# Latency pass over the first load, the MLP pipeline's ordering and waits, and the last residual add and store

A Trainium2 kernel in raw Bass, reviewed for correctness before it was run.

## The reference

~~~python
import numpy as np
import jax
import jax.numpy as jnp
def _softmax(x, axis=-1):
    return jax.nn.softmax(x, axis=axis)
def _gelu(x):
    return jax.nn.gelu(x, approximate=True)
def _silu(x):
    return jax.nn.silu(x)
def _sigmoid(x):
    return jax.nn.sigmoid(x)
def _layernorm(x, axis=-1, eps=1e-05):
    m = jnp.mean(x, axis=axis, keepdims=True)
    v = jnp.var(x, axis=axis, keepdims=True)
    return (x - m) / jnp.sqrt(v + eps)
def _scatter_add(tgt, idx, src, axis=0):
    return tgt.at[idx].add(src)
def _segment_sum(src, seg, n):
    return jax.ops.segment_sum(src, seg, n)
kernel_name = 'mk_sandwich_d1_jaxref_r8_2f93e9'
def setup_inputs(seed: int=0):
    np.random.seed(seed)
    _w = jnp.asarray
    def _L0_attn_setup():
        import math
        import jax, jax.numpy as jnp
        import numpy as np
        N_HEAD = 16
        key = jax.random.key(seed)
        k1, k2, k3, k4 = jax.random.split(key, 4)
        B, T, C, R = (4, 256, 128, 64)
        std = 0.02
        return {'hidden_states': jax.random.normal(k1, (B, T, C), dtype=jnp.float32), 'W_basis': jax.random.normal(k2, (R, C), dtype=jnp.float32) * std, 'W_v': jax.random.normal(k3, (C, C), dtype=jnp.float32) * std, 'b_v': jnp.zeros((C,), dtype=jnp.float32), 'W_o': jax.random.normal(k4, (C, C), dtype=jnp.float32) * std, 'b_o': jnp.zeros((C,), dtype=jnp.float32)}
    _L0_attn_in = _L0_attn_setup()
    def _L0_ffn_setup():
        import jax, jax.numpy as jnp
        import numpy as np
        D_IN, D_HID = (128, 512)
        def _ternary(key, shape):
            return jax.random.randint(key, shape, -1, 2).astype(jnp.float32)
        def _tlin(x, w, s):
            return jnp.einsum('bsi,oi->bso', x, w) * s
        key = jax.random.key(seed)
        ks = jax.random.split(key, 12)
        inv = lambda fan: 1.0 / np.sqrt(fan).astype(np.float32)
        return {'x': jax.random.normal(ks[0], (4, 256, D_IN), dtype=jnp.float32), 'w1_w': _ternary(ks[1], (D_HID, D_IN)), 'w1_s': jax.random.uniform(ks[2], (D_HID,), dtype=jnp.float32) * inv(D_IN), 'w2_w': _ternary(ks[3], (D_HID, D_IN)), 'w2_s': jax.random.uniform(ks[4], (D_HID,), dtype=jnp.float32) * inv(D_IN), 'h1_w': _ternary(ks[5], (D_HID, D_HID)), 'h1_s': jax.random.uniform(ks[6], (D_HID,), dtype=jnp.float32) * inv(D_HID), 'h2_w': _ternary(ks[7], (D_HID, D_HID)), 'h2_s': jax.random.uniform(ks[8], (D_HID,), dtype=jnp.float32) * inv(D_HID), 'w3_w': _ternary(ks[9], (D_IN, D_HID)), 'w3_s': jax.random.uniform(ks[10], (D_IN,), dtype=jnp.float32) * inv(D_HID)}
    _L0_ffn_in = _L0_ffn_setup()
    _d = {'L0_attn_hidden_states': _L0_attn_in['hidden_states'], 'L0_attn_W_basis': _L0_attn_in['W_basis'], 'L0_attn_W_v': _L0_attn_in['W_v'], 'L0_attn_b_v': _L0_attn_in['b_v'], 'L0_attn_W_o': _L0_attn_in['W_o'], 'L0_attn_b_o': _L0_attn_in['b_o'], 'L0_ffn_w1_w': _L0_ffn_in['w1_w'], 'L0_ffn_w1_s': _L0_ffn_in['w1_s'], 'L0_ffn_w2_w': _L0_ffn_in['w2_w'], 'L0_ffn_w2_s': _L0_ffn_in['w2_s'], 'L0_ffn_h1_w': _L0_ffn_in['h1_w'], 'L0_ffn_h1_s': _L0_ffn_in['h1_s'], 'L0_ffn_h2_w': _L0_ffn_in['h2_w'], 'L0_ffn_h2_s': _L0_ffn_in['h2_s'], 'L0_ffn_w3_w': _L0_ffn_in['w3_w'], 'L0_ffn_w3_s': _L0_ffn_in['w3_s']}
    _x0 = _d['L0_attn_hidden_states']
    _d['L0_attn_hidden_states'] = jax.random.normal(jax.random.fold_in(jax.random.key(seed), 1), (8, 1024, 128), dtype=_x0.dtype)
    del _x0
    return _d
def reference(L0_attn_hidden_states, L0_attn_W_basis, L0_attn_W_v, L0_attn_b_v, L0_attn_W_o, L0_attn_b_o, L0_ffn_w1_w, L0_ffn_w1_s, L0_ffn_w2_w, L0_ffn_w2_s, L0_ffn_h1_w, L0_ffn_h1_s, L0_ffn_h2_w, L0_ffn_h2_s, L0_ffn_w3_w, L0_ffn_w3_s):
    def _L0_attn_ref(hidden_states, W_basis, W_v, b_v, W_o, b_o):
        import math
        import jax, jax.numpy as jnp
        import numpy as np
        N_HEAD = 16
        B, T, C = hidden_states.shape
        nh = N_HEAD
        hd = C // nh
        R = W_basis.shape[0]
        latent = hidden_states @ W_basis.T
        v = hidden_states @ W_v.T + b_v
        v = v.reshape(B, T, nh, hd).transpose(0, 2, 1, 3)
        scores = jnp.einsum('bqr,bkr->bqk', latent, latent) * (1.0 / math.sqrt(R))
        causal = jnp.tril(jnp.ones((T, T), dtype=bool))
        scores = jnp.where(causal[None, :, :], scores, -jnp.inf)
        att = jax.nn.softmax(scores, axis=-1)
        y = jnp.einsum('bqk,bhkd->bhqd', att, v)
        y = y.transpose(0, 2, 1, 3).reshape(B, T, C)
        out = y @ W_o.T + b_o
        return out
    def _L0_ffn_ref(x, w1_w, w1_s, w2_w, w2_s, h1_w, h1_s, h2_w, h2_s, w3_w, w3_s):
        import jax, jax.numpy as jnp
        import numpy as np
        D_IN, D_HID = (128, 512)
        def _ternary(key, shape):
            return jax.random.randint(key, shape, -1, 2).astype(jnp.float32)
        def _tlin(x, w, s):
            return jnp.einsum('bsi,oi->bso', x, w) * s
        h = jax.nn.silu(_tlin(x, w1_w, w1_s)) * _tlin(x, w2_w, w2_s)
        h = jax.nn.gelu(_tlin(h, h1_w, h1_s), approximate=False)
        h = jax.nn.gelu(_tlin(h, h2_w, h2_s), approximate=False)
        return _tlin(h, w3_w, w3_s)
    x = L0_attn_hidden_states
    x = x + _layernorm(_L0_attn_ref(_layernorm(x, axis=-1), L0_attn_W_basis, L0_attn_W_v, L0_attn_b_v, L0_attn_W_o, L0_attn_b_o), axis=-1)
    x = x + _layernorm(_L0_ffn_ref(_layernorm(x, axis=-1), L0_ffn_w1_w, L0_ffn_w1_s, L0_ffn_w2_w, L0_ffn_w2_s, L0_ffn_h1_w, L0_ffn_h1_s, L0_ffn_h2_w, L0_ffn_h2_s, L0_ffn_w3_w, L0_ffn_w3_s), axis=-1)
    return x
_drawn_inputs = setup_inputs
def setup_inputs(seed=0):
    import zlib
    import numpy as np
    out = dict(_drawn_inputs(seed))
    spreads = {'L0_attn_b_v': (0.0, 0.1), 'L0_attn_b_o': (0.0, 0.1)}
    factors = {}
    for name, (base, spread) in spreads.items():
        noise = np.random.default_rng([zlib.crc32(name.encode()), seed]).standard_normal(out[name].shape)
        drawn = base * np.exp(spread * noise) if base else spread * noise
        out[name] = jnp.asarray(drawn.astype(out[name].dtype))
    for name, factor in factors.items():
        out[name] = (out[name] * factor).astype(out[name].dtype)
    return out
~~~

## The kernel before

This version passed the check below.

Parts that the change does not touch are left out, as marked.

~~~python
from contextlib import ExitStack
import concourse.bass as bass
from concourse import mybir
F32 = mybir.dt.float32
F32R = mybir.dt.float32r
BF16 = mybir.dt.bfloat16
I32 = mybir.dt.int32
U32 = mybir.dt.uint32
ALU = mybir.AluOpType
ACT = mybir.ActivationFunctionType
AX_X = mybir.AxisListType.X
P = 128
BANK = 512
EPS = 1e-5
NEG = -3.0e38
def layer_kernel(nc, x, w_basis_dup_t, w_v, w_o_t, b_v, b_o, w_mlp_t, s_mlp, s_down, out):
    T = x.shape[1]
    B = x.shape[0]
    C = x.shape[2]
    R = w_basis_dup_t.shape[1] // 2
    HID = w_mlp_t.shape[1]
    KC = HID // P
    NT = T // P
    HALVES = T // BANK
    G = B * T // BANK
    GT = BANK // P
    SCALE = float(R) ** -0.5
# ... lines 28 to 30 left out
    NCH = len(chunks)
# ... lines 32 to 36 left out
    NMX = len(max_chunks)
    W1, W2, WH1, WH2, W3 = 0, 1, 2, 2 + KC, 2 + 2 * KC
    WK = W3 + 1
    W_STEP = 3
    w_late = range(W_STEP * (B // 2 - 1), WK)
    assert w_mlp_t.shape[0] == WK * P and KC * C == HID
    with ExitStack() as ctx:
        def sb(name, shape, dt=F32, scope=ctx):
            return scope.enter_context(nc.sbuf_tensor(name, shape, dt))
        def sem(name):
            return ctx.enter_context(nc.semaphore(name))
# ... lines 48 to 77 left out
        with ExitStack() as one:
# ... lines 79 to 95 left out
            row_max = sb("row_max", [P, 2, NT], F32, one)
        with ExitStack() as two:
            gate = sb("gate", [P, 2, BANK], F32, two)
            h1_full = sb("h1_full", [P, KC, BANK], F32, two)
# ... lines 100 to 107 left out
            yt = sb("yt", [P, BANK], F32, two)
            y_ln = sb("y_ln", [P, GT, C], F32, two)
        with ExitStack() as one:
            ps = lambda name, shape: one.enter_context(nc.psum_tensor(name, shape, F32))
            ps_prep = ps("ps_prep", [P, 2, BANK])
            ps_max = ps("ps_max", [P, 2, BANK])
            ps_s = ps("ps_s", [P, 2, BANK])
            ps_o = ps("ps_o", [P, 2, BANK])
        with ExitStack() as two:
            ps = lambda name, shape: two.enter_context(nc.psum_tensor(name, shape, F32))
            ps_t = ps("ps_t", [P, GT, P])
            ps_y = ps("ps_y", [P, GT, P])
            ps_g = ps("ps_g", [P, 2, BANK])
            ps_u = ps("ps_u", [P, 2, BANK])
            ps_h = ps("ps_h", [P, 2, BANK])
        consts_ready = sem("consts_ready")
        w_attn_loaded = sem("w_attn_loaded")
        w_mlp_loaded = sem("w_mlp_loaded")
        s_loaded = sem("s_loaded")
        x_loaded = sem("x_loaded")
        out_stored = sem("out_stored")
        setup_pe = sem("setup_pe")
        setup_dve = sem("setup_dve")
        pool_step = sem("pool_step")
        w_hi_ready = sem("w_hi_ready")
        w_lo_ready = sem("w_lo_ready")
        flag_step = sem("flag_step")
        ln1_step = sem("ln1_step")
        ln1_var = sem("ln1_var")
        ln1_rstd = sem("ln1_rstd")
        ln1_ready = sem("ln1_ready")
        xn_ready = sem("xn_ready")
        xn_dve_ready = sem("xn_dve_ready")
        t_done = sem("t_done")
        xt_ready = sem("xt_ready")
# ... lines 143 to 160 left out
        o_ln_ready = sem("o_ln_ready")
        x1_ready = sem("x1_ready")
        both_step = sem("both_step")
        both_var = sem("both_var")
# ... lines 165 to 173 left out
        h1_hi_ready = sem("h1_hi_ready")
        h1_ready = sem("h1_ready")
        h2_done = sem("h2_done")
        h2_act = sem("h2_act")
        h2_hi_ready = sem("h2_hi_ready")
        h2_ready = sem("h2_ready")
        h3_done = sem("h3_done")
        h3_act = sem("h3_act")
        h3_hi_ready = sem("h3_hi_ready")
        h3_ready = sem("h3_ready")
        y_done = sem("y_done")
        yt_ready = sem("yt_ready")
        y_back = sem("y_back")
        y_ln_ready = sem("y_ln_ready")
        out_ready = sem("out_ready")
        class Steps:
            def __init__(self, eng, semaphore, base):
                self.eng, self.sem, self.value = eng, semaphore, base
            def then(self, ins):
                ins.then_inc(self.sem, 1)
                self.value = self.value + 1
                self.eng.wait_ge(self.sem, self.value)
        def aggregate(v, steps, stats, mean, var, d, eps):
            n = C // 2
            v.tensor_tensor(mean, stats[:, :, 1], stats[:, :, 4], ALU.add)
            steps.then(v.tensor_tensor(d, stats[:, :, 1], stats[:, :, 4], ALU.subtract))
            v.tensor_scalar(mean, mean, 0.5, None, ALU.mult)
            v.scalar_tensor_tensor(out=var, in0=stats[:, :, 2], scalar=2 * n * eps,
                                   in1=stats[:, :, 5], op0=ALU.add, op1=ALU.add)
            steps.then(v.scalar_tensor_tensor(out=d, in0=d, scalar=0.25, in1=d, op0=ALU.mult, op1=ALU.mult))
            return v.scalar_tensor_tensor(out=var, in0=var, scalar=0.5 / n, in1=d,
                                          op0=ALU.mult, op1=ALU.add)
        AGGREGATE_STEPS = 2
        x_cols, y_cols = slice(0, GT), slice(GT, 2 * GT)
        LN1_STEPS = 2 + AGGREGATE_STEPS
        POST_STEPS = 1 + AGGREGATE_STEPS + 1
        BOTH_STEPS = 1 + AGGREGATE_STEPS
        block = ctx.enter_context(nc.Block())
        @block.sync
        def _(sp):
            xr = x.rearrange("b (t p) c -> b p t c", p=P)
            def load_x(b, b_dram):
                sp.dma_start(x_sb[:, bass.ts(b, NT), :], xr[b_dram]).then_inc(x_loaded, 16)
            load_x(0, 0)
            for dst, src in ((w_basis[:], w_basis_dup_t), (w_v_sb[:], w_v), (w_o_sb[:], w_o_t),
                             (b_v_col[:], b_v), (b_o_bc[:], b_o.to_broadcast([P, C]))):
                sp.dma_start(dst, src).then_inc(w_attn_loaded, 16)
            for b in range(1, B):
                sp.wait_ge(x_loaded, 16 * b)
                load_x(b, b)
                if b == 2:
                    sp.dma_start(w_raw[:], w_mlp_t.rearrange("(k p) n -> p k n", p=P)).then_inc(w_mlp_loaded, 16)
            sp.dma_start(scales[:], s_mlp).then_inc(s_loaded, 16)
            sp.dma_start(s_down_col[:], s_down).then_inc(s_loaded, 16)
            outr = out.rearrange("b (h t p) c -> (b h) p t c", p=P, t=GT)
            with sp.Fori(0, G) as g:
                sp.wait_ge(out_ready, g + 1)
                sp.dma_start(outr[bass.ds(g, 1)].rearrange("g p t c -> (g p) t c"),
                             x_sb[:, bass.ts(g, GT), :]).then_inc(out_stored, 16)
            sp.wait_ge(out_stored, 16 * G)
        @block.gpsimd
        def _(pool):
            st = Steps(pool, pool_step, 0)
            st.then(pool.memset(ident[:], 0.0))
            st.then(pool.affine_select(out=ident[:], in_=ident[:], compare_op=ALU.not_equal, fill=1.0,
                                       base=0, pattern=[[-1, P]], channel_multiplier=1))
            st.then(pool.tensor_copy(ident_bf[:], ident[:]))
            st.then(pool.memset(mask_q[:], 0.0))
            st.then(pool.affine_select(out=mask_q[:], in_=mask_q[:], compare_op=ALU.is_ge, fill=NEG,
                                       base=0, pattern=[[-1, P]], channel_multiplier=1))
            st.then(pool.memset(mask_k[:], 0.0))
            st.then(pool.affine_select(out=mask_k[:], in_=mask_k[:], compare_op=ALU.is_ge, fill=NEG,
                                       base=0, pattern=[[1, P]], channel_multiplier=-1))
            st.then(pool.memset(ones[:], 1.0))
            for p in range(2):
# ... lines 249 to 251 left out
            def copy_hm(b, p):
                for h in range(HALVES):
                    s = slice(h * BANK, (h + 1) * BANK)
                    pool.wait_ge(hi_ready, HALVES * b + h + 1)
                    pool.tensor_tensor(lat_hm[p][0:R, s], lat_hh[p][0:R, s].bitcast(F32),
                                       ones[0:R, 0:1].to_broadcast([R, BANK]),
# ... lines 258 to 264 left out
            def add_x1(b):
                pool.wait_ge(o_ln_ready, b + 1)
                xs = x_sb[:, bass.ts(b, NT), :]
                pool.tensor_tensor(xs, xs, o_ln[:], ALU.add).then_inc(x1_ready, 1)
            def rstd_both(n, cols=slice(None)):
                pool.wait_ge(both_var, n + 1)
                pool.tensor_tensor(ln_rstd[:, cols], ln_var[:, cols], minus_half[:, cols],
                                   ALU.pow).then_inc(both_ready, 1)
            def lo_weights(k):
                pool.wait_ge(w_hi_ready, k + 1)
                w = bass.ds(k, 1)
                pool.tensor_tensor(w_lo[:, w], w_raw[:, w], w_hi[:, w].bitcast(F32),
                                   ALU.subtract).then_inc(w_lo_ready, 1)
# ... lines 278 to 281 left out
            def step(b, p, weights=(), first=False, last=False):
                if not first:
                    rstd_post(b - 1)
                copy_hm(b + 1, 1 - p)
                for k in weights:
                    lo_weights(k)
                if last:
                    rstd_both(0)
                else:
                    rstd1(b + 2)
                if not first:
                    add_x1(b - 1)
            step(0, 0, [0, 1], first=True)
            step(1, 1, [2])
            with pool.Fori(1, B // 2 - 1) as i:
                step(2 * i, 0, [W_STEP * i, W_STEP * i + 1])
                step(2 * i + 1, 1, [W_STEP * i + 2])
            step(B - 2, 0, w_late, last=True)
            rstd_post(B - 2)
            add_x1(B - 2)
            def add_y(g):
                pool.wait_ge(y_ln_ready, g + 1)
                xs = x_sb[:, bass.ts(g, GT), :]
                pool.tensor_tensor(xs, xs, y_ln[:], ALU.add).then_inc(out_ready, 1)
            rstd_both(1, x_cols)
            rstd_post(B - 1)
            rstd_both(2, x_cols)
            add_x1(B - 1)
            with pool.Fori(2, G - 2) as g:
                rstd_both(g + 1)
                add_y(g - 2)
            for g in range(G - 2, G + 2):
                rstd_both(g + 1, y_cols)
                add_y(g - 2)
        @block.scalar
        def _(act):
            def normalise(b, h, halves=1):
                if h == 0:
                    act.wait_ge(ln1_ready, b + 1)
                for t in half_tiles[h]:
                    ins = act.activation(xn[:, t, :], x_sb[:, bass.ds(b * NT + t, 1), :],
                                         ACT.Identity, bias=ln_bias[:, t:t + 1], scale=ln_rstd[:, t:t + 1])
                ins.then_inc(xn_ready, halves)
            def copy_xt(b):
                for h in range(HALVES):
                    act.wait_ge(t_done, HALVES * b + h + 1)
                    act.copy(xt[:, h * BANK:(h + 1) * BANK], ps_prep[:, h, :]).then_inc(xt_ready, 1)
            def round_lat(b, p, h):
                act.wait_ge(lat_done, HALVES * b + h + 1)
                act.copy(lat_hh[p][:, h * BANK:(h + 1) * BANK], ps_prep[:, h, :]).then_inc(hi_ready, 1)
            def exp(b, j):
# ... lines 333 to 341 left out
            def copy_max_row(b, p, bank):
                for h in range(HALVES):
                    act.wait_ge(max_row_done, HALVES * b + h + 1)
                    act.mul(lat_hm[p][R:R + 1, h * BANK:(h + 1) * BANK], bank[R:R + 1, h, :],
                            -1.0).then_inc(max_row_ready, 1)
            def hi_weights(k):
                act.wait_ge(w_mlp_loaded, 16)
                w = bass.ds(k, 1)
                act.copy(w_hi[:, w], w_raw[:, w]).then_inc(w_hi_ready, 1)
            def round_xt(g):
                act.wait_ge(t2_done, g + 1)
                act.copy(xt_hi[:, 0, :], ps_t[:].rearrange("p t c -> p (t c)")).then_inc(xt2_hi_ready, 1)
            def step(b, p, first=False, reuse=True, prep=True, norm=True, weights=()):
                if prep and not first:
                    copy_xt(b + 1)
                exp(b, 0)
                if prep and not first:
                    round_lat(b + 1, 1 - p, 0)
                exp(b, 1)
# ... lines 361 to 413 left out
            def gelu2(g, c):
                act.wait_ge(h2_done, KC * g + c + 1)
                if c >= 2:
                    act.wait_ge(h2_ready, KC * g + c - 1)
                act.activation(h2_full[:, c % 2, :], ps_h[:, c % 2, :], ACT.Gelu,
                               scale=scales[:, 2, c:c + 1]).then_inc(h2_act, 1)
            def hi_h2(g, c):
                act.wait_ge(h2_act, KC * g + c + 1)
                act.copy(h2_hi[:, c, :], h2_full[:, c % 2, :]).then_inc(h2_hi_ready, 1)
            def gelu3(g, c):
                act.wait_ge(h3_done, KC * g + c + 1)
                if c >= 2:
                    act.wait_ge(h3_ready, KC * g + c - 1)
# ... lines 427 to 433 left out
                act.activation(yt[:], ps_y[:].rearrange("p t n -> p (t n)"), ACT.Copy,
                               scale=s_down_col[:, 0:1]).then_inc(yt_ready, 1)
            def mlp_step(g, has_t=True, has_3=True, has_y=True, last_o=False):
                silu(g, 0)
                silu(g, 1)
                if last_o:
                    copy_o(B - 1, 1, NT - 3)
                if has_3:
                    hi_h2(g - 1, KC - 1)
                if has_y:
                    scale_y(g - 2)
                hi_h1(g, 0)
                silu(g, 2)
                hi_h1(g, 1)
                silu(g, 3)
                hi_h1(g, 2)
                if last_o:
                    copy_o(B - 1, 1, NT - 2)
                if has_3:
                    gelu3(g - 1, 0)
                hi_h1(g, 3)
                if last_o:
                    copy_o(B - 1, 1, NT - 1)
                if has_3:
                    gelu3(g - 1, 1)
                    hi_h3(g - 1, 0)
                if has_t:
                    round_xt(g + 1)
                if has_3:
                    hi_h3(g - 1, 1)
                    for c in range(2, KC):
                        gelu3(g - 1, c)
                        hi_h3(g - 1, c)
                for c in range(KC):
                    gelu2(g, c)
                    if c < KC - 1:
                        hi_h2(g, c)
            act.wait_ge(s_loaded, 32)
            mlp_step(0, has_3=False, has_y=False, last_o=True)
            mlp_step(1, has_y=False)
            with act.Fori(2, G - 1) as g:
                mlp_step(g)
            mlp_step(G - 1, has_t=False)
            hi_h2(G - 1, KC - 1)
            scale_y(G - 2)
            for c in range(KC):
                gelu3(G - 1, c)
                hi_h3(G - 1, c)
            scale_y(G - 1)
        @block.vector
        def _(v):
            def setup():
                v.wait_ge(w_attn_loaded, 80)
                v.tensor_copy(b_v_bc[:], b_v_col[:].to_broadcast([P, P])).then_inc(setup_dve, 1)
                v.wait_ge(setup_pe, 1)
                v.tensor_copy(w_vo[:], ps_prep[:, 0, 0:P]).then_inc(setup_dve, 1)
                v.wait_ge(setup_pe, 2)
                v.tensor_tensor(b_vo_bc[:], ps_prep[:, 1, 0:P], b_o_bc[:], ALU.add).then_inc(setup_dve, 1)
            def ln1_stats(b, half):
                if half == 0:
                    v.wait_ge(x_loaded, 16 * (b + 1))
                for t in half_tiles[half]:
                    ins = v.bn_stats(bn[:, t, :], x_sb[:, bass.ds(b * NT + t, 1), :])
                ins.then_inc(ln1_step, 1)
            def ln1_variance(b):
                v.wait_ge(ln1_step, LN1_STEPS * b + 2)
                aggregate(v, Steps(v, ln1_step, LN1_STEPS * b + 2), bn[:], ln_mean[:], ln_var[:],
                          ln_t[:], EPS).then_inc(ln1_var, 1)
            def ln1_scale(b):
                v.wait_ge(ln1_rstd, b + 1)
                v.scalar_tensor_tensor(out=ln_bias[:], in0=ln_mean[:], scalar=-1.0, in1=ln_rstd[:],
                                       op0=ALU.mult, op1=ALU.mult).then_inc(ln1_ready, 1)
            def lo_lat(b, p):
                for h in range(HALVES):
                    s = slice(h * BANK, (h + 1) * BANK)
                    v.wait_ge(hi_ready, HALVES * b + h + 1)
                    v.tensor_copy(lat_hl[p][0:R, s], lat_hh[p][0:R, s])
                    v.tensor_tensor(lat_hl[p][R:P, s], ps_prep[R:P, h, :],
# ... lines 512 to 514 left out
            def bias_values(b, p, h):
                v.wait_ge(val_done, HALVES * b + h + 1)
                n = BANK // P
                v.tensor_tensor(values[p][:, h * n:(h + 1) * n, 0:C],
                                ps_prep[:, h, :].rearrange("p (t c) -> p t c", c=C),
                                b_vo_bc[:].unsqueeze(1).to_broadcast([P, n, C]),
                                ALU.add).then_inc(val_ready, 1)
            def take_max(b, n):
                t, k, width = max_chunks[n]
# ... lines 524 to 536 left out
            def post_variance(b, p, ins):
# ... lines 538 to 542 left out
                st.then(aggregate(v, st, post_bn[:], post_mean[:], post_v[:], post_t[:], 0.0))
                v.tensor_tensor(post_v[:], post_v[:], post_r2[:], ALU.add).then_inc(post_var, 1)
            def post_normalise(b, p, tiles):
                for t in tiles:
# ... lines 547 to 550 left out
            def prep_step(b, p, first=False, last=False):
# ... lines 552 to 584 left out
                post_stats(b, p, range(5, NT - 2))
            def x1_stats(g, first):
                for t in range(GT):
                    ins = v.bn_stats(bn[:, first + t, :], x_sb[:, bass.ds(g * GT + t, 1), :])
                return ins
            def both_variance(n, ins, cols=slice(None)):
                st = Steps(v, both_step, BOTH_STEPS * n)
                st.then(ins)
# ... lines 593 to 605 left out
            def gate_h1(g, c):
                v.wait_ge(gate_ready, KC * g + c + 1)
                v.wait_ge(u_done, KC * g + c + 1)
                v.scalar_tensor_tensor(out=h1_full[:, c, :], in0=ps_u[:, c % 2, :],
                                       scalar=scales[:, 1, c:c + 1], in1=gate[:, c % 2, :],
                                       op0=ALU.mult, op1=ALU.mult).then_inc(gated, 1)
            def lo_h1(g, c):
                v.wait_ge(h1_hi_ready, KC * g + c + 1)
                v.tensor_tensor(h1_lo[:, c, :], h1_full[:, c, :], h1_hi[:, c, :].bitcast(F32),
                                ALU.subtract).then_inc(h1_ready, 1)
            def lo_h2(g, c):
                v.wait_ge(h2_hi_ready, KC * g + c + 1)
                v.tensor_tensor(h2_lo[:, c, :], h2_full[:, c % 2, :], h2_hi[:, c, :].bitcast(F32),
                                ALU.subtract).then_inc(h2_ready, 1)
            def lo_h3(g, c):
                v.wait_ge(h3_hi_ready, KC * g + c + 1)
                v.tensor_tensor(h3_lo[:, c, :], h3_full[:, c % 2, :], h3_hi[:, c, :].bitcast(F32),
                                ALU.subtract).then_inc(h3_ready, 1)
            def y_stats(g):
                v.wait_ge(y_back, g + 1)
                for t in range(GT):
                    ins = v.bn_stats(bn[:, GT + t, :], ps_y[:, t, :])
                return ins
            def normalise_y(g, first=False):
                if not first:
                    v.wait_ge(out_ready, g)
                for t in range(GT):
                    a = GT + t
                    ins = v.tensor_scalar(y_ln[:, t, :], ps_y[:, t, :], ln_mean[:, a:a + 1],
                                          ln_rstd[:, a:a + 1], ALU.subtract, ALU.mult)
                ins.then_inc(y_ln_ready, 1)
            def mlp_step(g, has_x=True, has_t=True, has_3=True, has_y=True, first_y=False,
                         wait_x1=False, post=()):
                gate_h1(g, 0)
                gate_h1(g, 1)
                if has_3:
                    lo_h2(g - 1, KC - 1)
                lo_h1(g, 0)
                gate_h1(g, 2)
                lo_h1(g, 1)
                gate_h1(g, 3)
                if has_3 and has_x:
                    if wait_x1:
                        v.wait_ge(x1_ready, B)
                    ins = x1_stats(g + 2, 0)
                lo_h1(g, 2)
                if has_y:
                    ins = y_stats(g - 2)
                if not has_3:
                    lo_h1(g, 3)
                    ins = x1_stats(g + 2, 0)
                cols = slice(None) if has_x and has_y else x_cols if has_x else y_cols
                both_variance(g + 1, ins, cols)
                if has_3:
                    lo_h1(g, 3)
                    lo_h3(g - 1, 0)
                if has_t:
                    lo_xt(g + 1)
                if has_3:
                    lo_h3(g - 1, 1)
                v.wait_ge(both_ready, g + 2)
                if has_y:
                    normalise_y(g - 2, first_y)
                if has_3:
                    lo_h3(g - 1, 2)
                if has_x:
                    normalise_x1(g + 2)
                if has_3:
                    lo_h3(g - 1, 3)
                for c in range(KC - 1):
                    lo_h2(g, c)
                    if c < len(post):
                        post[c]()
            ln1_stats(0, 0)
            ln1_stats(0, 1)
            ln1_variance(0)
            setup()
            ln1_scale(0)
            for t in half_tiles[1]:
                ins = v.tensor_scalar(xn[:, t, :], x_sb[:, t, :], ln_mean[:, t:t + 1],
                                      ln_rstd[:, t:t + 1], ALU.subtract, ALU.mult)
            ins.then_inc(xn_dve_ready, 1)
            v.wait_ge(xn_ready, HALVES)
            ln1_stats(1, 0)
            ln1_stats(1, 1)
            ln1_variance(1)
            lo_lat(0, 0)
            for n in range(NMX):
                take_max(0, n)
                if n == 0:
# ... lines 696 to 700 left out
            join_max(0)
            prep_step(0, 0, first=True)
            prep_step(1, 1)
            with v.Fori(1, B // 2 - 1) as i:
                for p in range(2):
                    prep_step(2 * i + p, p)
            prep_step(B - 2, 0, last=True)
            post_variance(B - 2, 0, post_stats(B - 2, 0, range(NT - 2, NT)))
            v.wait_ge(both_ready, 1)
# ... lines 710 to 713 left out
            v.wait_ge(flag_step, 2)
            v.tensor_scalar(lo_flag[:], ps_prep[0:1, 1, 0:1], 0.0, None,
                            ALU.is_gt).then_inc(flag_step, 1)
            lo_xt(0)
            normalise_x1(1, GT)
            v.wait_ge(post_ready, B - 1)
            post_normalise(B - 2, 0, range(NT))
            v.wait_ge(s_loaded, 32)
            last = B - 1
            mlp_step(0, has_3=False, has_y=False,
                     post=[lambda: post_stats(last, 1, half_tiles[0]),
                           lambda: post_variance(last, 1, post_stats(last, 1, half_tiles[1]))])
            v.wait_ge(post_ready, B)
            mlp_step(1, has_y=False, post=[lambda: post_normalise(last, 1, half_tiles[0]),
                                           lambda: post_normalise(last, 1, half_tiles[1])])
            mlp_step(2, first_y=True, wait_x1=True)
            with v.Fori(3, G - 2) as g:
                mlp_step(g)
            mlp_step(G - 2, has_x=False)
            mlp_step(G - 1, has_x=False, has_t=False)
            lo_h2(G - 1, KC - 1)
            both_variance(G + 1, y_stats(G - 2), y_cols)
            lo_h3(G - 1, 0)
            lo_h3(G - 1, 1)
            v.wait_ge(both_ready, G + 2)
            normalise_y(G - 2)
            lo_h3(G - 1, 2)
            lo_h3(G - 1, 3)
            both_variance(G + 2, y_stats(G - 1), y_cols)
            v.wait_ge(both_ready, G + 3)
            normalise_y(G - 1)
        @block.tensor
        def _(pe):
            pe.wait_ge(consts_ready, 1)
            pe.wait_ge(w_attn_loaded, 80)
            pe.matmul(ps_prep[:, 0, 0:P], w_v_sb[:], w_o_sb[:], start=True, stop=True).then_inc(setup_pe, 1)
            pe.wait_ge(setup_dve, 1)
            pe.matmul(ps_prep[:, 1, 0:P], b_v_bc[:], w_o_sb[:], start=True, stop=True).then_inc(setup_pe, 1)
            pe.wait_ge(setup_dve, 3)
            def transpose_x(b, h):
                pe.wait_ge(xn_ready, HALVES * b + h + 1)
                for t in half_tiles[h]:
                    c = t * P - h * BANK
                    ins = pe.transpose(ps_prep[:, h, c:c + P], xn[:, t, :], ident[:])
                ins.then_inc(t_done, 1)
            def latents(b, h):
                pe.wait_ge(xt_ready, HALVES * b + h + 1)
                pe.matmul(ps_prep[:, h, :], w_basis[:], xt[:, h * BANK:(h + 1) * BANK],
                          start=True, stop=True).then_inc(lat_done, 1)
            def make_values(b, h):
                pe.wait_ge(lo_ready, HALVES * b + h + 1)
                for t in half_tiles[h]:
                    c = t * P - h * BANK
                    ins = pe.matmul(ps_prep[:, h, c:c + P], xt[:, t * P:(t + 1) * P], w_vo[:],
                                    start=True, stop=True)
                ins.then_inc(val_done, 1)
            def max_scores(b, p, n):
                t, k, width = max_chunks[n]
                if n == 0:
                    pe.wait_ge(hi_ready, HALVES * (b + 1))
                    pe.wait_ge(lo_ready, HALVES * b + 1)
                if n == 1:
                    pe.wait_ge(lo_ready, HALVES * (b + 1))
                if n >= 2:
                    pe.wait_ge(max_ready, NMX * b + n - 1)
                end = (t + 1) * P
                own = k + width == end
                ins = pe.matmul(ps_max[:, n % 2, 0:width], lat_hh[p][:, t * P:end],
                                lat_hl[p][:, k:k + width], start=True, stop=not own)
                if own:
                    ins = pe.matmul(ps_max[:, n % 2, width - P:width], ident_bf[:], mask_q[:],
                                    start=False, stop=True)
                ins.then_inc(max_scores_done, 1)
            def lay_max(b, bank):
                pe.wait_ge(max_joined, b + 1)
                pe.wait_ge(val_ready, HALVES * (b + 1))
                for t in range(NT):
                    h, c = divmod(t * P, BANK)
# ... lines 792 to 795 left out
            def scores(b, p, j):
                if j == 0:
                    pe.wait_ge(max_row_ready, HALVES * (b + 1))
                    pe.wait_ge(hm_ready, HALVES * (b + 1))
                for n, (jj, q, width) in enumerate(chunks):
                    if jj != j:
# ... lines 802 to 822 left out
            def prep_step(b, p, first=False):
# ... lines 824 to 826 left out
                if not first:
                    pe.wait_ge(max_row_ready, HALVES * (b + 1))
                    transpose_x(b + 1, 0)
                    transpose_x(b + 1, 1)
# ... lines 831 to 884 left out
            def transpose_x1(g):
                pe.wait_ge(xn2_ready, g + 1)
                for t in range(GT):
                    ins = pe.transpose(ps_t[:, t, :], xn2[:, t, :], ident[:])
                ins.then_inc(t2_done, 1)
# ... lines 890 to 892 left out
            for t in range(NT - 3):
# ... lines 894 to 897 left out
                if t == NT - 4:
                    pe.wait_ge(flag_step, 1)
                    pe.matmul(ps_prep[0:1, 1, 0:1], lo_max[:], ones[:, 0:1], start=True,
                              stop=True).then_inc(flag_step, 1)
            scores(last, 1, NT - 1)
            pe.wait_ge(flag_step, 3)
            any_lo = pe.value_load(lo_flag[0:1, 0:1], min_val=0, max_val=1)
            def product(bank, weights, hi, lo, general, ready=None, before=0):
                for k, (chunk, cols) in enumerate(weights):
                    if ready is not None:
                        pe.wait_ge(ready, before + k + 1)
                    passes = [(w_hi, hi), (w_hi, lo)] + ([(w_lo, hi)] if general else [])
                    for n, (w, h) in enumerate(passes):
                        ins = pe.matmul(bank, w[:, chunk, cols], h[:, k, :], start=(k == 0 and n == 0),
                                        stop=(k == len(weights) - 1 and n == len(passes) - 1))
                return ins
            def columns(c):
                return slice(c * P, (c + 1) * P)
            def up(g, c, general):
                if c == 0:
                    pe.wait_ge(xt2_ready, g + 1)
                if c >= 2:
                    pe.wait_ge(gated, KC * g + c - 1)
                product(ps_g[:, c % 2, :], [(W1, columns(c))], xt_hi, xt_lo, general).then_inc(g_done, 1)
                product(ps_u[:, c % 2, :], [(W2, columns(c))], xt_hi, xt_lo, general).then_inc(u_done, 1)
            def hidden2(g, general, first=False):
                pe.wait_ge(h1_ready, KC * (g + 1))
                for c in range(KC):
                    if first and c < 2:
                        pe.wait_ge(o_ready, NT * B - 1 + c)
                    if c >= 2:
                        pe.wait_ge(h2_act, KC * g + c - 1)
                    elif not first:
                        pe.wait_ge(h3_act, KC * g + c - 1)
                    product(ps_h[:, c % 2, :], [(WH1 + k, columns(c)) for k in range(KC)], h1_hi, h1_lo,
                            general).then_inc(h2_done, 1)
            def hidden3(g, c, general):
                if c == 0:
                    pe.wait_ge(h2_ready, KC * (g + 1))
                if c >= 2:
                    pe.wait_ge(h3_act, KC * g + c - 1)
                product(ps_h[:, c % 2, :], [(WH2 + k, columns(c)) for k in range(KC)], h2_hi, h2_lo,
                        general).then_inc(h3_done, 1)
            def down(g, general, first=False):
                if not first:
                    pe.wait_ge(y_ln_ready, g)
                product(ps_y[:].rearrange("p t n -> p (t n)"), [(W3, columns(k)) for k in range(KC)],
                        h3_hi, h3_lo, general, h3_ready, KC * g).then_inc(y_done, 1)
            def transpose_y(g):
                pe.wait_ge(yt_ready, g + 1)
                for t in range(GT):
                    ins = pe.transpose(ps_y[:, t, :], yt[:, t * P:(t + 1) * P], ident[:])
                ins.then_inc(y_back, 1)
            def mlp_step(g, general, has_t=True, has_3=True, has_y=True, first=False):
                if first:
                    pe.wait_ge(probs_ready, NCH * B)
                up(g, 0, general)
                up(g, 1, general)
                if first:
                    attend(last, 1, NT - 3)
                if has_t:
                    transpose_x1(g + 1)
                up(g, 2, general)
                up(g, 3, general)
                if first:
                    attend(last, 1, NT - 2)
                    attend(last, 1, NT - 1)
                if has_y:
                    transpose_y(g - 2)
                if has_3:
                    for c in range(KC):
                        hidden3(g - 1, c, general)
                hidden2(g, general, first)
                if has_3:
                    down(g - 1, general, not has_y)
            def mlp(general):
                mlp_step(0, general, has_3=False, has_y=False, first=True)
                mlp_step(1, general, has_y=False)
                with pe.Fori(2, G - 1) as g:
                    mlp_step(g, general)
                mlp_step(G - 1, general, has_t=False)
                for c in range(KC):
                    hidden3(G - 1, c, general)
                    if c == 0:
                        transpose_y(G - 2)
# ... lines 983 to 988 left out
def kernel(**inputs):
# ... lines 990 to 1011 left out
    for name, value in in_map.items():
        value = np.ascontiguousarray(value)
        arrays[name + "_dram"] = value
        args.append(nc.dram_tensor(name + "_dram", value.shape, mb.dt.from_np(value.dtype),
                                   kind="ExternalInput").ap())
    x = in_map["x"]
    args.append(nc.dram_tensor("out_dram", x.shape, mb.dt.from_np(x.dtype), kind="ExternalOutput").ap())
# ... lines 1019 to 1022 left out
~~~

## The change

The change shortens the start, the steady state and the tail of a hand-synchronised attention and MLP kernel. The first batch arrives as two half-loads with their own semaphores, so statistics can start on the first half. In the MLP loop the third-layer Gelu and the statistics move earlier, and the two hidden-layer products wait for their input chunks one at a time instead of all four. At the end VectorE performs the last residual add itself and releases the last store through its own semaphore.

~~~diff
--- before.py
+++ after.py
@@ -123,8 +123,9 @@
         consts_ready = sem("consts_ready")
         w_attn_loaded = sem("w_attn_loaded")
         w_mlp_loaded = sem("w_mlp_loaded")
         s_loaded = sem("s_loaded")
+        x0_loaded = [sem(f"x0_loaded{h}") for h in range(HALVES)]
         x_loaded = sem("x_loaded")
         out_stored = sem("out_stored")
         setup_pe = sem("setup_pe")
         setup_dve = sem("setup_dve")
@@ -185,8 +186,9 @@
         yt_ready = sem("yt_ready")
         y_back = sem("y_back")
         y_ln_ready = sem("y_ln_ready")
         out_ready = sem("out_ready")
+        last_out_ready = sem("last_out_ready")
         class Steps:
             def __init__(self, eng, semaphore, base):
                 self.eng, self.sem, self.value = eng, semaphore, base
             def then(self, ins):
@@ -211,26 +213,31 @@
         block = ctx.enter_context(nc.Block())
         @block.sync
         def _(sp):
             xr = x.rearrange("b (t p) c -> b p t c", p=P)
-            def load_x(b, b_dram):
-                sp.dma_start(x_sb[:, bass.ts(b, NT), :], xr[b_dram]).then_inc(x_loaded, 16)
-            load_x(0, 0)
+            for h in range(HALVES):
+                s = half_tiles[h]
+                sp.dma_start(x_sb[:, s.start:s.stop, :], xr[0, :, s.start:s.stop]).then_inc(x0_loaded[h], 16)
             for dst, src in ((w_basis[:], w_basis_dup_t), (w_v_sb[:], w_v), (w_o_sb[:], w_o_t),
                              (b_v_col[:], b_v), (b_o_bc[:], b_o.to_broadcast([P, C]))):
                 sp.dma_start(dst, src).then_inc(w_attn_loaded, 16)
             for b in range(1, B):
-                sp.wait_ge(x_loaded, 16 * b)
-                load_x(b, b)
+                if b > 1:
+                    sp.wait_ge(x_loaded, 16 * (b - 1))
+                sp.dma_start(x_sb[:, bass.ts(b, NT), :], xr[b]).then_inc(x_loaded, 16)
                 if b == 2:
                     sp.dma_start(w_raw[:], w_mlp_t.rearrange("(k p) n -> p k n", p=P)).then_inc(w_mlp_loaded, 16)
             sp.dma_start(scales[:], s_mlp).then_inc(s_loaded, 16)
             sp.dma_start(s_down_col[:], s_down).then_inc(s_loaded, 16)
             outr = out.rearrange("b (h t p) c -> (b h) p t c", p=P, t=GT)
-            with sp.Fori(0, G) as g:
-                sp.wait_ge(out_ready, g + 1)
+            def store(g):
                 sp.dma_start(outr[bass.ds(g, 1)].rearrange("g p t c -> (g p) t c"),
                              x_sb[:, bass.ts(g, GT), :]).then_inc(out_stored, 16)
+            with sp.Fori(0, G - 1) as g:
+                sp.wait_ge(out_ready, g + 1)
+                store(g)
+            sp.wait_ge(last_out_ready, 1)
+            store(G - 1)
             sp.wait_ge(out_stored, 16 * G)
         @block.gpsimd
         def _(pool):
             st = Steps(pool, pool_step, 0)
@@ -309,11 +316,12 @@
             add_x1(B - 1)
             with pool.Fori(2, G - 2) as g:
                 rstd_both(g + 1)
                 add_y(g - 2)
-            for g in range(G - 2, G + 2):
+            for g in range(G - 2, G + 1):
                 rstd_both(g + 1, y_cols)
                 add_y(g - 2)
+            rstd_both(G + 2, y_cols)
         @block.scalar
         def _(act):
             def normalise(b, h, halves=1):
                 if h == 0:
@@ -445,13 +453,13 @@
                 hi_h1(g, 0)
                 silu(g, 2)
                 hi_h1(g, 1)
                 silu(g, 3)
+                if has_3:
+                    gelu3(g - 1, 0)
                 hi_h1(g, 2)
                 if last_o:
                     copy_o(B - 1, 1, NT - 2)
-                if has_3:
-                    gelu3(g - 1, 0)
                 hi_h1(g, 3)
                 if last_o:
                     copy_o(B - 1, 1, NT - 1)
                 if has_3:
@@ -488,11 +496,13 @@
                 v.wait_ge(setup_pe, 1)
                 v.tensor_copy(w_vo[:], ps_prep[:, 0, 0:P]).then_inc(setup_dve, 1)
                 v.wait_ge(setup_pe, 2)
                 v.tensor_tensor(b_vo_bc[:], ps_prep[:, 1, 0:P], b_o_bc[:], ALU.add).then_inc(setup_dve, 1)
-            def ln1_stats(b, half):
-                if half == 0:
-                    v.wait_ge(x_loaded, 16 * (b + 1))
+            def ln1_stats(b, half, first=False):
+                if first:
+                    v.wait_ge(x0_loaded[half], 16)
+                elif half == 0:
+                    v.wait_ge(x_loaded, 16 * b)
                 for t in half_tiles[half]:
                     ins = v.bn_stats(bn[:, t, :], x_sb[:, bass.ds(b * NT + t, 1), :])
                 ins.then_inc(ln1_step, 1)
             def ln1_variance(b):
@@ -643,27 +653,26 @@
                 lo_h1(g, 0)
                 gate_h1(g, 2)
                 lo_h1(g, 1)
                 gate_h1(g, 3)
-                if has_3 and has_x:
-                    if wait_x1:
-                        v.wait_ge(x1_ready, B)
+                if not has_3:
+                    lo_h1(g, 2)
+                    lo_h1(g, 3)
+                if wait_x1:
+                    v.wait_ge(x1_ready, B)
+                if has_x:
                     ins = x1_stats(g + 2, 0)
-                lo_h1(g, 2)
                 if has_y:
                     ins = y_stats(g - 2)
-                if not has_3:
-                    lo_h1(g, 3)
-                    ins = x1_stats(g + 2, 0)
                 cols = slice(None) if has_x and has_y else x_cols if has_x else y_cols
                 both_variance(g + 1, ins, cols)
                 if has_3:
+                    lo_h3(g - 1, 0)
+                    lo_h1(g, 2)
                     lo_h1(g, 3)
-                    lo_h3(g - 1, 0)
+                    lo_h3(g - 1, 1)
                 if has_t:
                     lo_xt(g + 1)
-                if has_3:
-                    lo_h3(g - 1, 1)
                 v.wait_ge(both_ready, g + 2)
                 if has_y:
                     normalise_y(g - 2, first_y)
                 if has_3:
@@ -675,10 +684,10 @@
                 for c in range(KC - 1):
                     lo_h2(g, c)
                     if c < len(post):
                         post[c]()
-            ln1_stats(0, 0)
-            ln1_stats(0, 1)
+            ln1_stats(0, 0, first=True)
+            ln1_stats(0, 1, first=True)
             ln1_variance(0)
             setup()
             ln1_scale(0)
             for t in half_tiles[1]:
@@ -741,8 +750,11 @@
             lo_h3(G - 1, 3)
             both_variance(G + 2, y_stats(G - 1), y_cols)
             v.wait_ge(both_ready, G + 3)
             normalise_y(G - 1)
+            v.wait_ge(y_ln_ready, G)
+            xs = x_sb[:, (G - 1) * GT:G * GT, :]
+            v.tensor_tensor(xs, xs, y_ln[:], ALU.add).then_inc(last_out_ready, 1)
         @block.tensor
         def _(pe):
             pe.wait_ge(consts_ready, 1)
             pe.wait_ge(w_attn_loaded, 80)
@@ -920,25 +932,24 @@
                     pe.wait_ge(gated, KC * g + c - 1)
                 product(ps_g[:, c % 2, :], [(W1, columns(c))], xt_hi, xt_lo, general).then_inc(g_done, 1)
                 product(ps_u[:, c % 2, :], [(W2, columns(c))], xt_hi, xt_lo, general).then_inc(u_done, 1)
             def hidden2(g, general, first=False):
-                pe.wait_ge(h1_ready, KC * (g + 1))
                 for c in range(KC):
                     if first and c < 2:
                         pe.wait_ge(o_ready, NT * B - 1 + c)
                     if c >= 2:
                         pe.wait_ge(h2_act, KC * g + c - 1)
                     elif not first:
                         pe.wait_ge(h3_act, KC * g + c - 1)
                     product(ps_h[:, c % 2, :], [(WH1 + k, columns(c)) for k in range(KC)], h1_hi, h1_lo,
-                            general).then_inc(h2_done, 1)
+                            general, h1_ready if c == 0 else None, KC * g).then_inc(h2_done, 1)
             def hidden3(g, c, general):
-                if c == 0:
-                    pe.wait_ge(h2_ready, KC * (g + 1))
-                if c >= 2:
+                if c < 2:
+                    pe.wait_ge(h2_act, KC * g + c + 3)
+                else:
                     pe.wait_ge(h3_act, KC * g + c - 1)
                 product(ps_h[:, c % 2, :], [(WH2 + k, columns(c)) for k in range(KC)], h2_hi, h2_lo,
-                        general).then_inc(h3_done, 1)
+                        general, h2_ready if c == 0 else None, KC * g).then_inc(h3_done, 1)
             def down(g, general, first=False):
                 if not first:
                     pe.wait_ge(y_ln_ready, g)
                 product(ps_y[:].rearrange("p t n -> p (t n)"), [(W3, columns(k)) for k in range(KC)],
~~~

## The check

The check is the build for the chip, then a run in the instruction-level simulator with its race detector on. The run must end, and the outputs must be finite and agree with the reference within bounds. The ways it can end:

A. it passes
B. a data race: two accesses to the same memory (SBUF, PSUM or DRAM) that nothing orders, a PSUM bank conflict among them
C. a semaphore race: a wait that different increments can meet, or an increment or clear that is not ordered with a wait and can change what the wait sees
D. deadlock or hang: instructions wait on each other for ever, whether the build finds the cycle, the simulator stops, or the run times out
E. NaN or inf turns up in an output or on the way
F. wrong values: finite, but they differ from the reference by more than the check allows
G. a read of memory that was never written or still holds another tile's data, or an access out of bounds
H. the build refuses the kernel: no space, an operand or instruction that the hardware rules do not allow, or a check of the builder such as low-precision accumulation
I. the chip stops the program with an error

## The review, before the run

Sizes: B=8, NT=8, HALVES=2, G=16, GT=4, KC=4.

**PSUM banks of `ps_h`.** This is the riskiest edit, because `hidden3` no longer waits for all of `h2_ready` before its first write.
- The new guard is `pe.wait_ge(h2_act, KC * g + c + 3)`. For c=0 it needs `gelu2(g,2)`, the last reader of bank 0. For c=1 it needs `gelu2(g,3)`, the last reader of bank 1.
- c=2 and c=3 keep the `h3_act` wait.
- `hidden2` keeps its `h3_act`, `h2_act` and `o_ready` waits, so the `ps_o` alias at 63 and 64 still holds.

**Chunked operands.** `product` waits `before + k + 1` ahead of chunk k.
- `lo_h1` and `lo_h2` increment in chunk order, and each has waited for the matching hi copy. Hi and lo of chunk k are therefore both ready.
- Writers of later chunks touch disjoint bytes. `down` already used this pattern.
- The c=0 product still ends at `KC*g+4`, so the next `up` inherits the same ordering on `ps_g` and `ps_u`.

**`h3_full[0]` with `gelu3(g-1,0)` moved up.**
- Its previous DVE reader is `lo_h3(g-2,2)`, in DVE step g-1, and `gelu3` itself waits on `h3_ready` only for c>=2.
- ScalarE has already passed `hi_h1(g,1)`, which needs the gated value from `gate_h1(g,1)` in DVE step g. `silu(g,3)` needs the same value. The read is therefore ordered before the write.

**Cycle search in step g.**
- ACT `gelu3(g-1,0)` needs PE `hidden3(g-1,0)`. That needs `up(g,3)` (gated `KC*g+2`), `transpose_y(g-2)` (`scale_y`, earlier on ACT) and `lo_h2(g-1,3)` (DVE, after `gate_h1(g,1)`). None of these needs `hi_h1(g,2)`.
- DVE `lo_h3(g-1,0)` now precedes `lo_h1(g,2)`. It needs ACT `hi_h3(g-1,0)`, which follows `hi_h1(g,2)`, `hi_h1(g,3)` and `gelu3(g-1,1)`. Those need the four gates, already issued, and `hidden3(g-1,1)`. PE runs that before `hidden2(g)`, so unfinished `h1_ready` cannot block it.
- `y_stats(g-2)` moves ahead of `lo_h1(g,2)`. PE's `transpose_y(g-2)` does not need that chunk.
- `lo_xt(g+1)` after `lo_h3(g-1,1)` is safe: ACT runs `round_xt(g+1)` before `hi_h3(g-1,1)`. `normalise_x1` still follows `lo_xt`, protecting `xn2` and `ps_t`.
- Step 2's `x1_ready` wait needs Pool's `add_x1(7)`. That depends on DVE work of steps 0 and 1 only.

**DVE variants.** Step 0 keeps its effective order. Step 1 has x statistics only. Steps 14 and 15 have y only. `ins` is always the last statistics instruction issued, and `cols` matches Pool's calls.

**Input loads.**
- `x_loaded` now gets 7×16=112. `ln1_stats(b)` waits `16*b`, at most 112. Batch 0 uses `x0_loaded[half]`.
- Loads after b=1 wait for `16*(b-1)`, so only one transfer on that semaphore is in flight.
- ACT and Pool see batch 0 through DVE's chain.

**Tail.**
- Pool runs `add_y(0..14)`, giving `out_ready` 15. SP's loop waits at most 15, and `normalise_y(15)` waits exactly 15 before overwriting `y_ln`.
- Pool still issues `rstd_both(18)`, which DVE needs (`both_ready` 19).
- DVE waits `y_ln_ready` 16 before reading its own output. `x_sb` tiles 60–63 were last written by `add_x1(7)`, already waited for at step 2. Pool's last add and SP's concurrent store touch tiles 56–59.
- SP waits `last_out_ready` 1 and then stores. There are 16 stores, so `out_stored` reaches 256 as waited.

**Shapes and numerics.** The last add is [128,4,128] on both sides, fp32, starting at partition 0. The arithmetic is otherwise unchanged. Static `bass.ds` and `bass.ts` are already used elsewhere.

**Least trust.** The `ps_h` handover in `hidden3` deserves it most. Next is `half_tiles[h].start`, whose definition is left out; its uses alongside `range(...)` arguments suggest a range. A hidden extra wait on `x_loaded` at 128 would hang, but nothing visible suggests one.

Chances: A 89%, B 4%, C 1%, D 3%, E 0.5%, F 1%, G 0.5%, H 1%, I 0%.

Forecast: A.

## The result

The version passed the check.

## An earlier try

An earlier version of this change failed with a data race:

~~~text
PsumBankConflict: PSUM bank conflict (core 0): Activation READ(ps_h) and the earlier PE WRITE(ps_h) both use PSUM bank 6, partitions 0-31, and nothing orders them: the earlier instruction is PE instruction #2405 and engine Activation is only synchronized with PE instructions through #2387. Two engines may not access one 2048-byte PSUM bank within the same 32-partition quadrant at the same time, reads included and whether or not their bytes overlap (here partitions 0-127 on PE and 0-127 on Activation): the bank is one single-ported RAM per partition and the hardware does not arbitrate. On trn2 the NEFF runs to completion and NRT reports TRAINIUM_NC_ERROR_TYPE_PSUM_COLLISION (NRT_EXEC_COMPLETED_WITH_ERR, code 1004), a colliding read can return corrupted data and a colliding Activation or DVE write is mostly dropped; measured for every pairing of a PE write, an Activation read or write and a DVE read or write in one block, clean across quadrants and across banks. Order the two with a semaphore wait, or put them on different banks. (neuron-cc's scheduler fences such pairs, in a pass concourse does not run; Tile serializes the accesses to each PSUM bank.)
[cut]
~~~

From that version to this one:

~~~diff
--- before.py
+++ after.py
@@ -937,19 +937,21 @@
                     if first and c < 2:
                         pe.wait_ge(o_ready, NT * B - 1 + c)
                     if c >= 2:
                         pe.wait_ge(h2_act, KC * g + c - 1)
                     elif not first:
                         pe.wait_ge(h3_act, KC * g + c - 1)
                     product(ps_h[:, c % 2, :], [(WH1 + k, columns(c)) for k in range(KC)], h1_hi, h1_lo,
                             general, h1_ready if c == 0 else None, KC * g).then_inc(h2_done, 1)
             def hidden3(g, c, general):
-                if c >= 2:
+                if c < 2:
+                    pe.wait_ge(h2_act, KC * g + c + 3)
+                else:
                     pe.wait_ge(h3_act, KC * g + c - 1)
                 product(ps_h[:, c % 2, :], [(WH2 + k, columns(c)) for k in range(KC)], h2_hi, h2_lo,
                         general, h2_ready if c == 0 else None, KC * g).then_inc(h3_done, 1)
             def down(g, general, first=False):
                 if not first:
                     pe.wait_ge(y_ln_ready, g)
                 product(ps_y[:].rearrange("p t n -> p (t n)"), [(W3, columns(k)) for k in range(KC)],
                         h3_hi, h3_lo, general, h3_ready, KC * g).then_inc(y_done, 1)
             def transpose_y(g):
~~~

## Which parts matter

Each of these was run through the same check:

- the change without its part at lines 215 to 233 (from `def load_x(b, b_dram):`) of the kernel before: deadlocked ("DeadlockException: Deadlock detected! / simulate(): machine quiescent with 45 timeline(s) still parked — deadlock: /   core 0 I-1259: parked on SemWait { wait: SyncWait { sync_type: semaphore, id: 104, ant_name: Some("x0_loaded0"), wait_mode: sem_ge_imm, wait_value: Some(16), wait_reg: None }, receive_overhead_ns: 7 }")
- the change without its part at lines 745 to 940 (from `@block.tensor`) of the kernel before: deadlocked ("DeadlockException: Deadlock detected! / simulate(): machine quiescent with 5 timeline(s) still parked — deadlock: /   core 0 I-4949: parked on SemWait { wait: SyncWait { sync_type: semaphore, id: 97, ant_name: Some("barrier_Pool_Activation_PE_DVE_SP_release"), wait_mode: sem_ge_imm, wait_value: Some(1), wait_reg: None }, receive_overhead_ns: 4 }")

## Why

**The `ps_h` handover from `hidden2` to `hidden3`.** `ps_h` has two banks: index 0 serves c=0 and c=2, and index 1 serves c=1 and c=3. Before the change, `hidden3` waited for `h2_ready` at `KC * (g + 1)` ahead of its first matmul. That value implies all four `gelu2` reads, so the operand wait also protected the banks.

The change waits chunk by chunk. By its operand wait alone, the first matmul of `hidden3(g, 0)` now needs only `h2_ready` at `KC*g + 1`, which implies `gelu2(g, 0)`. It does not imply `gelu2(g, 2)`, the last reader of that bank.

The earlier try had exactly this hole and failed with a bank conflict on bank 6. Counting `ps_t` as bank 0, `ps_y` as 1, `ps_g` as 2–3 and `ps_u` as 4–5, bank 6 is `ps_h[:, 0, :]`. The only difference to this version is `pe.wait_ge(h2_act, KC * g + c + 3)`. For c=0 it needs `gelu2(g, 2)` and for c=1 `gelu2(g, 3)`, so those two runs decide this point.

By the visible lines the exposed place is the last trip, g = G-1. In earlier trips `hidden3(g, 0)` follows `up(g+1, 2)`, which waits on `gated` from the next step. That gate comes after `silu(g+1, 0)`, which ScalarE issues after `gelu2(g, 3)`. The `silu` body is left out, so this leans on its increment.

After `mlp_step(G - 1)` no `up` stands between. The numbers fit if only matmuls are numbered and each chunk has two passes. Take #2387 as the end of `hidden2(G-1, 2)`. Then `hidden2(G-1, 3)` is #2388–2395, `down(G-2)` is #2396–2403, and #2405 is the second matmul of `hidden3(G-1, 0)`. This agrees with the message but does not prove it.

**No cycle from the new wait.** `gelu2(g, 3)` needs `h2_done` at `KC*g + 4`, from `hidden2(g, 3)`, which is earlier on PE. It also needs `h2_ready` at `KC*g + 2`, from `lo_h2(g, 1)`. Neither needs `hidden3(g, ...)`. `h2_act` reaches `KC*g + 4`, the largest value waited for.

**First load.** The two half-loads are in flight together and each has its own semaphore. The DMA page of the Trainium skill says that transfers sharing a semaphore can fill each other's count. One semaphore with waits at 16 and 32 would therefore have been weak (not run).

With the SP part left out, `load_x(0, 0)` still increments `x_loaded`, and the loop still waits for `out_ready` up to 16. DVE's first wait, `v.wait_ge(x0_loaded[half], 16)`, then has no producer. The reported deadlock is parked there.

**Tail.** Pool adds groups 0 to 14, so `out_ready` ends at 15 and `normalise_y(15)` waits for 15. DVE waits `y_ln_ready` at G, adds into tiles 60–63 and raises `last_out_ready`, which SP waits for before the last store. Pool's last add and its store touch tiles 56–59.

The second left-out part contains both this add and the `hidden2`/`hidden3` edits. Its deadlock is explained by SP waiting on `last_out_ready` with no producer, which keeps SP from the closing barrier. The old PE waits give no cycle, because PE issues `hidden3(g-1, ...)` before `hidden2(g)`. The printed line names only the barrier, so SP's position is inferred.

**Reordered MLP work.** DVE now runs `lo_h3(g-1, 0)` before `lo_h1(g, 2)`. It needs `hidden3(g-1, 1)`, since `gelu3(g-1, 1)` precedes `hi_h3(g-1, 0)` on ScalarE. PE issues that product before `hidden2(g)`, where the missing `h1` chunks are wanted, so nothing closes a loop.

**Not settled.** No run isolates the moved `gelu3`, the DVE reorder or the chunked `h1_ready` wait, and none shows any gain in time.

## On a chip

The pass does not show that the kernel is faster on a chip, and no timing is shown. Agreement on the device also depends on the real `Gelu` and `Exp` tables, which the ScalarE activation page of the Trainium skill describes as fitted to an error budget per function rather than exact. No run on a chip is shown.

## The review in hindsight

The forecast was right, and the deciding step was the first item: "For c=0 it needs `gelu2(g,2)`, the last reader of bank 0." It saw that chunked operand waits no longer protect the bank, matched each bank index to its last reader, and checked the new wait value against it. It also named the "`ps_h` handover in `hidden3`" as the place of least trust, which is where the earlier try broke.

There is one real gap. The "Cycle search in step g" covers the moved `gelu3`, the moved `lo_h3`, `y_stats` and `lo_xt`, but not the new `h2_act` wait itself. `gelu2` waits on `h2_ready` for c >= 2, so PE waiting on `gelu2(g, 3)` had to be checked against `lo_h2(g, 1)`. The visible lines close it: that work does not need `hidden3(g, ...)`, only the products of earlier steps, which PE has issued before the wait.

It did not say in which trips the guard carries weight. The last `hidden3` calls, after `mlp_step(G - 1)`, have no `up` of a following step in front of them, and that is where the visible ordering is thinnest.

The semaphore totals (`x_loaded` 112, `out_ready` 15, `out_stored` 256) were right.

## What to carry to other kernels

When one wait for a whole operand is split into waits per chunk, list everything the old wait also ordered, above all the last read of the PSUM bank about to be written, and give that bank its own wait. Check the trips outside the loop separately, because work that orders two engines in the steady state may be absent there. When a first load or a last step is given its own semaphore, move the producer, the waiter and every count together: both runs with a part left out deadlocked, one of them on a semaphore that was left with no producer.
